# A change to a kernel

A Trainium2 kernel in raw Bass. Each change is traced through the code before it is run; then its result is given, and at the end why.

## The inputs

From the reference program:

~~~python
kernel_name = 'mk_flamingo_gated_d1_seqx_r4_f1eb8e'
~~~

The reference program's inputs, by name, type and shape:

~~~text
x: float32 [4, 1024, 256]
ctx_1024: float32 [4, 77, 256]
mask_Bx1xSxS2_if1: int32 [4, 1, 1024, 77]
g_xattn: float32 [1]
g_ffn: float32 [1]
L0_xattn_w_q: float32 [256, 256]
L0_xattn_b_q: float32 [256]
L0_xattn_w_k: float32 [256, 256]
L0_xattn_b_k: float32 [256]
L0_xattn_w_v: float32 [256, 256]
L0_xattn_b_v: float32 [256]
L0_xattn_w_o: float32 [256, 256]
L0_xattn_b_o: float32 [256]
L0_ffn_gate_w: float32 [4, 256]
L0_ffn_eg: float32 [4, 688, 256]
L0_ffn_eu: float32 [4, 688, 256]
L0_ffn_ed: float32 [4, 256, 688]
L0_ffn_sg: float32 [688, 256]
L0_ffn_su: float32 [688, 256]
L0_ffn_sd: float32 [256, 688]
~~~

## The kernel

This version passes the check below. Parts that the changes do not touch are left out, as marked.

~~~python
import concourse.bass as bass
from concourse import mybir
from contextlib import ExitStack
fp32 = mybir.dt.float32
f32r = mybir.dt.float32r
i32 = mybir.dt.int32
u8 = mybir.dt.uint8
ALU = mybir.AluOpType
ACT = mybir.ActivationFunctionType
AX = mybir.AxisListType
P = 128
B, S, H = 4, 1024, 256
SK = 77
NH, DH = 16, 16
N = B * S
NT = N // P
UT = 2
NU = NT // UT
UB = NU // B
# ... lines 20 to 24 left out
E = 4
EPS = 1e-5
TOPK = 2
FF = 688
FC = -(-FF // P)
FH = FF // 2
GU_CUTS = ((0, 512), (512, 1024), (1024, 2 * FF))
GUB = len(GU_CUTS)
FT = FF - (FC - 1) * P
# ... lines 34 to 40 stand in the diff
LAST_UP = (FC - 1) * P + LO_AT
SGU = LAST_UP + FT
FIRST = 4
LATE = (NU + 2 - FIRST) // 2
SB0 = 16512
SB1 = 229376
def value_pieces():
    for m in range(KC):
        for hh in range(HH):
            k = 0
            while k < SK:
                row = hh * SK + k
                n = min(SK - k, P - row % P)
                yield m, hh, k, k + n, m * CH + row // P, row % P
                k += n
class Home:
    def __init__(self, nc, at, end):
        self.nc, self.at, self.end = nc, at, end
    def sb(self, name, shape, dt=fp32):
        size = 4
        for n in shape[1:]:
            size *= n
        size = -(-size // 32) * 32
        assert self.at + size <= self.end, (name, self.at, size, self.end)
        t = self.nc.alloc_sbuf_tensor_at(name, shape, dt, offset=self.at)
        self.at += size
        return t
def flamingo(nc, x, ctx_in, mask, g_x, g_f, w_q, b_q, w_k, b_k, w_v, b_v, w_o, b_o,
# ... lines 69 to 76 left out
    AT = [SB0, SB0 + E * GU1 + GAP]
    AT += [AT[1] + E * GU1 + GAP]
    AT += [AT[2] + E * WD1]
    REST = AT[3] + E * WD1
# ... lines 81 to 84 left out
    rest = Home(nc, REST, SB1)
    ident = rest.sb("ident", [P, P])
    tgf = rest.sb("tgf", [P, 1])
    expert_of = rest.sb("expert_of", [1, NS], i32)
    slots = rest.sb("slots", [P, NS])
    slot_id = rest.sb("slot_id", [P, NS], i32)
    after = rest.at
# ... lines 92 to 104 left out
def attend_share_route(nc, v):
    ident, tgf, xf, out, AT, GU1, WD1, rest = (v[k] for k in ("ident", "tgf", "xf", "out", "AT", "GU1", "WD1", "rest"))
# ... lines 107 to 113 left out
    with st:
# ... lines 115 to 123 left out
        sb = Home(nc, AT[0], AT[0] + 3 * GU1).sb
# ... lines 125 to 128 left out
        sb = Home(nc, AT[1], AT[1] + 3 * GU1).sb
# ... lines 130 to 132 left out
        sb = Home(nc, AT[2], AT[2] + 3 * WD1).sb
        qT = [sb(f"qT_{s}", [P, 2, KC, UT * P], f32r) for s in ("hi", "lo")]
        kTs = [sb(f"kT_{s}", [P, KC, B * SK], f32r) for s in ("hi", "lo")]
        xnT = sb("xnT", [P, 2, KC, UT * P])
        sb = Home(nc, AT[3], AT[3] + 2 * WD1).sb
        vall = sb("vall", [SK, B, H])
        wq = sb("wq", [P, KC, H])
        wo = sb("wo", [P, KC, H])
        kT = sb("kT", [P, KC, B * SK])
        mask_in = sb("mask_in", [P, 2, UT, SK], i32)
        sb = Home(nc, AT[3] + 2 * WD1, AT[3] + 3 * WD1).sb
# ... lines 144 to 146 left out
        for k in range(2):
            sb = Home(nc, AT[k] + 2 * GU1, AT[k] + 3 * GU1).sb
            at_row.append(sb(f"at_row{k}", [P, EG, P], f32r))
            at_val.append(sb(f"at_val{k}", [P, EG, 3, NSP], f32r))
        sb = Home(nc, AT[2] + 2 * WD1, AT[2] + 3 * WD1).sb
        at_til = [sb(f"at_til{k}", [P, EG, NSP]) for k in range(2)]
        sb = rest.sb
        lg = sb("lg", [P, NT, E])
        th = sb("th", [P, 2, UT * P])
        ah = sb("ah", [P, 2, UT * P])
        pro = Home(nc, rest.at, rest.at + 6144)
        hid = sb("shid", [P, FC, UT * P])
        ctx_sb = pro.sb("ctx_sb", [SK, B, H])
        pro = Home(nc, rest.at, rest.at + 6144)
        hT = [sb("shT_hi", [P, FC, UT * P], f32r)]
        ctxT = pro.sb("ctxT", [P, KC, B * SK])
        wk = pro.sb("wk", [P, KC, H])
        pro = Home(nc, rest.at, rest.at + 5120)
# ... lines 165 to 168 left out
        pro = Home(nc, rest.at, rest.at + 4096)
# ... lines 170 to 182 left out
        blind = sb("blind", [P, 2, UT, SK], i32)
# ... lines 184 to 186 left out
        rinv = sb("rinv", [P, UT, NH])
        half = sb("half", [P, UT])
        epst = sb("epst", [P, UT])
        minus = sb("minus", [P, UT])
        bst = [sb(f"bst{k}", [P, UT, 6]) for k in range(2)]
# ... lines 192 to 207 stand in the diff
        eq = sb("eq", [P, NT, E])
        pick = [sb(f"pick{k}", [P, NT, E]) for k in range(TOPK)]
        sel = sb("sel", [P, NT, E])
        ttmp = sb("ttmp", [P, NT, E])
        cum = sb("cum", [P, E, NT])
        taken, top1, top2, den, one_row = (sb(n, [P, NT]) for n in ("taken", "top1", "top2", "den", "one_row"))
        total, base, count, padded, start = (sb(n, [P, E]) for n in ("total", "base", "count", "padded", "start"))
        padded_i = sb("padded_i", [P, E], i32)
        posf, row_f, til_f = (sb(n, [P, NE]) for n in ("posf", "row_f", "til_f"))
        pos_i, row_i, til_i = (sb(n, [P, NE], i32) for n in ("pos_i", "row_i", "til_i"))
        weight = sb("weight", [P, TOPK, NT])
        w_parts = [sb(f"w_{s}", [P, NE], f32r) for s in ("hi", "lo")]
        tile_at, te, hit = (sb(n, [1, NS]) for n in ("tile_at", "te", "hit"))
        spare = sb("spare", [P, NS])
# ... lines 222 to 227 left out
        s_x = [sem(f"s_x{k}") for k in range(XR)]
        s_x1st = [sem(f"s_x1st{k}") for k in range(XR)]
# ... lines 230 to 238 left out
        (s_bst1, s_mv1, s_ve1, s_pw1, s_rs1, s_xh, s_xb, s_xT, s_xTc, s_q, s_qhi, s_qlo, s_blind, s_S, s_cp, s_max,
         s_exp, s_rec, s_P, s_T, s_Tc, s_PV, s_oT, s_Wo, s_x1, s_bst2, s_mv2, s_ve2, s_pw2, s_rs2, s_xn, s_xnT,
         s_xnc, s_xnhi, s_xnlo, s_lg, s_lgc, s_F, s_th, s_ah, s_hid, s_hhi, s_hlo, s_hlast, s_D, s_y, s_wtr, s_whi,
         s_wlo) = (sem("m" + n) for n in (
             "s_bst1 s_mv1 s_ve1 s_pw1 s_rs1 s_xh s_xb s_xT s_xTc s_q s_qhi s_qlo s_blind s_S s_cp s_max "
             "s_exp s_rec s_P s_T s_Tc s_PV s_oT s_Wo s_x1 s_bst2 s_mv2 s_ve2 s_pw2 s_rs2 s_xn s_xnT "
# ... lines 245 to 253 left out
        VPIECES = sum(1 for _ in value_pieces())
# ... lines 255 to 257 left out
        PER = sum(len(groups[m]) for m in "gud")
        PIECES = NE // EG
        def has(n):
            return 0 <= n < NU
# ... lines 262 to 270 left out
        def fill(i):
# ... lines 272 to 274 left out
            if (i - FIRST) % 2:
                return {"A": ("F", n, 2), "B": ("F", n, 3), "C": ("F", n, 4), "D": ("F", n, 5)}
# ... lines 277 to 280 left out
        def w_group(w):
            if w < 8:
                kind, k, part = "gu"[w // 4], w // 2 % 2, w % 2
                return kind, k, 4 * part, 4 - 2 * part
# ... lines 285 to 297 left out
        def e_group(G):
            e, r = divmod(G, PER)
# ... lines 300 to 302 left out
        def matrix_of(G):
            e, r = divmod(G, PER)
            return 3 * e + (r // len(GU) if r < 2 * len(GU) else 2)
        def groups_before(q):
            return q // 3 * PER + q % 3 * len(GU)
        def raw_count(q):
            return sum((16 if i % 3 == 2 else 32) for i in range(q + 1) if i % 2 == q % 2)
        def e_part(G, s):
            e, kind, k, c0, cn = e_group(G)
            bank = p_s[:, G % 4, :]
            if kind == "d":
                return (ewd[s][:, e * FC + c0:e * FC + c0 + cn, :],
                        bank[:, 0:cn * H].rearrange("p (c h) -> p c h", h=H))
            o = 0 if kind == "g" else FF
# ... lines 317 to 335 stand in the diff
        AFTER_UNIT = {q: unit_of(groups_before(q - 1) - 1) for q in range(2, 3 * E)}
        TAILS_AT = [AFTER[PER * e + PER - 1] - 2 for e in range(E - 1)]
        def columns(g):
            return slice(g * EG, (g + 1) * EG)
        @block.sync
        def _(sp):
            def load_x(n):
                if n >= XR:
                    sp.wait_ge(s_x1st[n % XR], 16 * (n // XR))
                    sp.wait_ge(s_xn, n - XR + 1)
                sp.dma_start(xr[:, n % XR, :, :], x_u[:, n, :, :]).then_inc(s_x[n % XR], 16)
# ... lines 347 to 357 stand in the diff
                                 allow_slow_non_contiguous=True).then_inc(s_vblk[b % 2], 16)
            def store_x1(n):
                sp.wait_ge(s_x1, n + 1)
                sp.dma_start(x1_d[n], xr[:, n % XR, :, :].rearrange("p t h -> p (t h)")).then_inc(s_x1st[n % XR], 16)
            def store_xn(n):
                sp.wait_ge(s_xn, n + 1)
# ... lines 364 to 371 left out
            def load_x1(n):
                sp.wait_ge(s_x1st[n % XR], 16 * (n // XR + 1))
# ... lines 374 to 378 left out
            def expert_matrix(q):
                if q < 2:
                    sp.wait_ge(s_wtr, PER)
# ... lines 382 to 386 left out
            load_x(0)
# ... lines 388 to 390 left out
            load_x(1)
# ... lines 392 to 394 left out
            for k, kind in enumerate("gu"):
                src = v["s" + kind]
                sp.dma_start(raw[k][:, 0:(FC - 1) * H].rearrange("p (c h) -> p c h", h=H),
                             src[0:full, :].rearrange("(c p) h -> p c h", p=P)).then_inc(s_sraw[kind], 16)
                sp.dma_start(raw[k][0:FT, (FC - 1) * H:FC * H], src[full:FF, :]).then_inc(s_sraw[kind], 16)
# ... lines 400 to 406 stand in the diff
            sp.wait_ge(s_z, 1)
# ... lines 408 to 417 stand in the diff
                odd = (i - FIRST) % 2
                if i == FIRST:
                    load_rows(1)
                    expert_matrix(0)
                    expert_matrix(1)
# ... lines 423 to 429 left out
                    load_x1(n + 1)
                if has(i - 2):
                    store_xnT(i - 2)
                if i == FIRST - 2:
                    load_rows(0)
# ... lines 435 to 440 stand in the diff
                if has(n + 1):
                    load_rows(n + 1)
                for q in range(2, 3 * E):
                    if AFTER_UNIT[q] == n:
                        expert_matrix(q)
# ... lines 446 to 457 left out
        def _(pool):
            def rstd(n, k, s_mv, s_ve, s_pw, s_rs, s_used):
# ... lines 460 to 462 left out
                pool.tensor_tensor(rs[k][:, par, :], mv[k][:, par, :, 1], epst[:, :], ALU.add).then_inc(s_ve, 1)
                pool.tensor_tensor(nb[k][:, par, :], mv[k][:, par, :, 0], minus[:, :], ALU.mult).then_inc(s_ve, 1)
# ... lines 465 to 467 left out
                pool.tensor_tensor(nb[k][:, par, :], nb[k][:, par, :], rs[k][:, par, :], ALU.mult).then_inc(s_rs, 1)
            def rstd1(n):
                rstd(n, 0, s_mv1, s_ve1, s_pw1, s_rs1, s_xh)
            def rstd2(n):
                rstd(n, 1, s_mv2, s_ve2, s_pw2, s_rs2, s_xn)
            def residual_bias(n):
# ... lines 474 to 476 left out
                u = xr[:, n % XR, :, :]
                pool.tensor_tensor(u, u, bog[:, :].unsqueeze(1).broadcast_to([P, UT, H]), ALU.add).then_inc(s_xb, 1)
            def normalise(n, j):
# ... lines 480 to 482 left out
                pool.tensor_tensor(pr_, pr_, rinv[:, t, m * HH:(m + 1) * HH].unsqueeze(2).broadcast_to([P, HH, SK]),
                                   ALU.mult).then_inc(s_P, 1)
            def key_block(b, s, m, done):
                return pool.tensor_tensor(
                    kblk[s][:, b % 2, m * HW:(m + 1) * HW].rearrange("p (h k) -> p h k", h=HH),
                    kTs[s][:, m, b * SK:(b + 1) * SK].unsqueeze(1).broadcast_to([P, HH, SK]),
                    own[:, :].unsqueeze(2).broadcast_to([P, HH, SK]), ALU.mult).then_inc(done, 1)
            def xn_lo(n):
                pool.wait_ge(s_xnhi, n + 1)
                pool.wait_ge(s_xin[n % 2], 16 * (n // 2 + 1))
                wait(pool, s_F, FC * (n - 1))
                pool.tensor_tensor(xns[1][:, n % 2, :, :], xin[:, n % 2, :, :], xns[0][:, n % 2, :, :],
                                   ALU.subtract).then_inc(s_xnlo, 1)
# ... lines 496 to 533 left out
            def tails(e):
                q = 3 * e + 2
                pool.wait_ge(s_raw[q % 2], raw_count(q))
                if e == 0:
                    pool.wait_ge(s_wtr, PER)
                else:
                    pool.wait_ge(s_etr, PER * e)
                src = raw[q % 2][:, 0:KC * FF].rearrange("p (c i) -> p c i", i=FF)[:, :, FF - FT:FF]
# ... lines 542 to 547 stand in the diff
                pool.affine_select(out=below[:, :], in_=below[:, :], compare_op=ALU.is_gt, fill=0.0, base=0,
                                   pattern=[[1, P]], channel_multiplier=-1).then_inc(s_consts, 1)
                for k in range(TOPK):
                    pool.iota(ids[:, k, :], pattern=[[P, NT]], base=-N, channel_multiplier=1,
                              allow_small_or_imprecise_dtypes=True).then_inc(s_iota, 1)
                pool.iota(iota_row[:, :], pattern=[[1, P]], base=0, channel_multiplier=0,
                          allow_small_or_imprecise_dtypes=True).then_inc(s_iota, 1)
                pool.iota(iota_til[:, :], pattern=[[1, NSP]], base=0, channel_multiplier=0,
                          allow_small_or_imprecise_dtypes=True).then_inc(s_iota, 1)
                pool.iota(row_at[:, :], pattern=[[0, 1]], base=0, channel_multiplier=1,
                          allow_small_or_imprecise_dtypes=True).then_inc(s_iota, 1)
                pool.iota(tile_at_i[:, :], pattern=[[P, NS]], base=0, channel_multiplier=0).then_inc(s_iota, 1)
            def step(i):
                n = (i - FIRST) // 2
# ... lines 562 to 569 stand in the diff
                    rstd2(i - 2)
                if has(i):
                    normalise(i, 0)
                if i >= FIRST and odd:
                    h_lo(n, 0)
                    h_lo(n, 1)
# ... lines 576 to 581 left out
                if i % UB in (1, 2) and i // UB + 1 < B:
                    b = i // UB + 1
                    wait(pool, s_S, 4 * UB * (b - 1))
                    for m in range(KC):
                        key_block(b, i % UB - 1, m, s_kbnext)
                if has(i):
                    normalise(i, 2)
                if i >= FIRST and odd:
                    h_lo(n, 3)
                    h_lo(n, 4)
                if i >= FIRST - 1 and odd:
                    xn_lo(n + 1)
                if has(i):
# ... lines 595 to 600 stand in the diff
                pool.wait_ge(s_til, g + 1)
                if g >= 2:
                    pool.wait_ge(s_spread, g - 1)
                pool.wait_ge(s_iota, 6)
                pool.tensor_tensor(at_val[g % 2][:, :, 0, :], at_til[g % 2][:, :, :],
                                   id_cols[:, columns(g)].unsqueeze(2).broadcast_to(shape), ALU.mult).then_inc(s_vid, 1)
                pool.tensor_tensor(at_val[g % 2][:, :, 2, :], at_til[g % 2][:, :, :],
                                   w_parts[1][:, columns(g)].unsqueeze(2).broadcast_to(shape),
                                   ALU.mult).then_inc(s_vlo, 1)
            def extra(k):
                g, r = divmod(k - ONE_HOT, 4)
                if 0 <= g < PIECES and r == 1:
                    values(g)
                for e in range(E - 1):
                    if TAILS_AT[e] == k:
                        tails(e)
            for n in range(LATE, NU):
                k = 7 * (n - LATE)
                extra(k)
                extra(k + 1)
                extra(k + 2)
# ... lines 622 to 631 stand in the diff
                h_lo(n, 4)
            tails(E - 1)
        @block.scalar
        def _(act):
            def normed(n):
                par = n % 2
                act.wait_ge(s_rs1, n + 1)
                wait(act, s_xT, n)
                for t in range(UT):
                    last = act.activation(xh[:, t, :], xr[:, n % XR, t, :], ACT.Identity,
                                          bias=nb[0][:, par, t:t + 1], scale=rs[0][:, par, t:t + 1])
                last.then_inc(s_xh, 1)
            def normed_2(n):
                par = n % 2
                act.wait_ge(s_rs2, n + 1)
                wait(act, s_xnT, n - 1)
                wait(act, s_xnst[par], 16 * (n // 2))
                for t in range(UT):
                    last = act.activation(xn[:, par, t, :], xr[:, n % XR, t, :], ACT.Identity,
                                          bias=nb[1][:, par, t:t + 1], scale=rs[1][:, par, t:t + 1])
                last.then_inc(s_xn, 1)
# ... lines 653 to 694 left out
            def xn_hi(n):
                act.wait_ge(s_xin[n % 2], 16 * (n // 2 + 1))
                wait(act, s_F, FC * (n - 1))
                act.activation(xns[0][:, n % 2, :, :], xin[:, n % 2, :, :], ACT.Copy).then_inc(s_xnhi, 1)
# ... lines 699 to 710 left out
            def w_hi(w):
# ... lines 712 to 717 left out
                else:
                    for dst, src in w_pieces(swgu[0], k, "gu".index(kind), c0, cn, bank):
                        last = act.activation(dst, src, ACT.Copy)
                last.then_inc(s_whi, 1)
            def e_hi(G):
# ... lines 723 to 727 left out
                if G == 2 * PER:
                    act.wait_ge(s_spread, PIECES)
# ... lines 730 to 732 left out
                if G == LAST3:
                    act.wait_ge(s_F, FC * NU)
                if G == LAST3 + 2 * len(GU):
                    act.wait_ge(s_D, NU)
                dst, src = e_part(G, 0)
                act.activation(dst, src, ACT.Copy).then_inc(s_ehi, 1)
# ... lines 739 to 756 left out
            def step(i):
# ... lines 758 to 775 left out
                    h_hi(n, 0)
                    h_hi(n, 1)
                if has(i):
                    exps(i, 1, 0, HH // 2)
                if f and odd:
# ... lines 781 to 792 stand in the diff
                    h_hi(n, 2)
                if f:
                    gate(n, 4 if odd else 1)
                if has(i - 2):
                    xn_copy(i - 2)
# ... lines 798 to 813 left out
                if i >= FIRST - 1 and odd:
                    xn_hi(n + 1)
# ... lines 816 to 825 left out
            def weigh():
                act.wait_ge(s_p, 1)
                act.activation(pr[:, :, :], ex[:, :, :], ACT.Exp).then_inc(s_ex, 1)
# ... lines 829 to 833 left out
            for n in range(LATE, NU):
                k = 7 * (n - LATE)
                gate(n, 0)
                extra(k)
                gate(n, 1)
                extra(k + 1)
                extra(k + 2)
# ... lines 841 to 852 stand in the diff
                gate(n, 5)
                h_hi(n, 4)
                extra(k + 6)
                h_hi(n, 5)
            for G in range(LAST3, PER * E):
                e_hi(G)
        @block.vector
        def _(dve):
# ... lines 861 to 871 left out
            def stats_1(n):
                dve.wait_ge(s_x[n % XR], 16 * (n // XR + 1))
                wait(dve, s_rs1, n - 1)
                settle()
                stats(n, xr[:, n % XR, :, :], 0, s_bst1, s_mv1)
            def attended(n):
                slot = xr[:, n % XR, :, :]
                dve.wait_ge(s_Wo, n + 1)
                dve.wait_ge(s_xb, n + 1)
                nc.vector.scalar_tensor_tensor(out=slot, in0=cols(p_m[:, :]), scalar=tgx[:, :], in1=slot,
                                               op0=ALU.mult, op1=ALU.add).then_inc(s_x1, 1)
            def stats_2(n):
                slot = xr[:, n % XR, :, :]
# ... lines 885 to 888 left out
            def q_lo(n):
                dve.wait_ge(s_qhi, n + 1)
                for m in range(KC):
                    last = nc.vector.scalar_tensor_tensor(
                        out=qT[1][:, n % 2, m, :], in0=p_m[:, m * UT * P:(m + 1) * UT * P], scalar=bq[:, m:m + 1],
                        in1=qT[0][:, n % 2, m, :], op0=ALU.add, op1=ALU.subtract)
# ... lines 895 to 899 left out
            def half_max(n, j):
# ... lines 901 to 911 left out
                nc.vector.tensor_reduce(negmax[:, t, m * HH:(m + 1) * HH].rearrange("p (n h) -> p n h", h=4), sc,
                                        AX.X, ALU.max, negate=True).then_inc(s_max, 1)
# ... lines 914 to 918 left out
            def inner(n, c):
# ... lines 920 to 925 left out
                nc.vector.scalar_tensor_tensor(out=ah[0:r, c % 2, :], in0=th[0:r, c % 2, :], scalar=1.0,
                                               in1=bank[0:r, 0:UT * P], op0=ALU.add, op1=ALU.mult).then_inc(s_ah, 1)
# ... lines 928 to 930 left out
                nc.vector.tensor_tensor(hid[0:r, c, :], up, ah[0:r, c % 2, :], ALU.mult).then_inc(s_hid, 1)
# ... lines 932 to 935 left out
            def result(n):
# ... lines 937 to 941 left out
                nc.vector.scalar_tensor_tensor(out=yout[:, n % 2, :, :], in0=cols(d_bank(n)[:, :]),
                                               scalar=tgfh[:, :], in1=x1in[:, n % 2, :, :], op0=ALU.mult,
                                               op1=ALU.add).then_inc(s_y, 1)
            def w_lo(w):
# ... lines 946 to 951 left out
                else:
                    j = "gu".index(kind)
                    for (dst, src), (hi, _) in zip(w_pieces(swgu[1], k, j, c0, cn, bank),
                                                   w_pieces(swgu[0], k, j, c0, cn, bank)):
                        last = nc.vector.tensor_tensor(dst, src, hi, ALU.subtract)
                last.then_inc(s_wlo, 1)
            def e_lo(G):
                dve.wait_ge(s_ehi, G + 1)
                dst, src = e_part(G, 1)
                nc.vector.tensor_tensor(dst, src, e_part(G, 0)[0], ALU.subtract).then_inc(s_elo, 1)
            def key_hi(m):
                nc.vector.tensor_tensor(
                    kblk[0][:, 0, m * HW:(m + 1) * HW].rearrange("p (h k) -> p h k", h=HH),
                    kTs[0][:, m, 0:SK].unsqueeze(1).broadcast_to([P, HH, SK]),
                    own[:, :].unsqueeze(2).broadcast_to([P, HH, SK]), ALU.mult).then_inc(s_kbhi, 1)
# ... lines 967 to 972 left out
            for k in range(KC):
                dve.wait_ge(s_ctxps, k + 1)
                nc.vector.tensor_copy(ctxT[:, k, :], p_s[:, k, 0:B * SK]).then_inc(s_ctxT, 1)
            stats_1(0)
            dve.wait_ge(s_bias, 48)
            for m in range(KC):
                dve.wait_ge(s_kps, m + 1)
                nc.vector.tensor_scalar(kT[:, m, :], p_s[:, 2 + m, 0:B * SK], bk[:, m:m + 1], DH ** -0.5,
                                        ALU.add, ALU.mult).then_inc(s_kT, 1)
# ... lines 982 to 989 left out
            for k in range(2):
                dve.wait_ge(s_vps, k + 1)
                nc.vector.tensor_tensor(vall[:, 2 * k:2 * k + 2, :], cols(p_f[k][0:SK, :]),
                                        bv[:, :].unsqueeze(1).broadcast_to([SK, 2, H]), ALU.add).then_inc(s_vall, 1)
            stats_1(1)
            dve.wait_ge(s_tg, 2)
            nc.vector.tensor_scalar(bog[:, :], bog[:, :], tgx[:, :], None, ALU.mult).then_inc(s_bog, 1)
            nc.vector.tensor_scalar(tgfh[:, :], tgf[:, :], 0.5, None, ALU.mult).then_inc(s_tgh, 1)
# ... lines 998 to 1045 left out
            for i in range(NU + 2):
                step(i)
            chain = [0]
            def link(ins):
                chain[0] += 1
                ins.then_inc(s_route, 1)
# ... lines 1052 to 1061 stand in the diff
            def below_top():
                dve.wait_ge(s_lgc, NU)
                dve.wait_ge(s_xn, NU)
                for k in range(XR):
                    dve.wait_ge(s_x1st[k], 16 * len(range(k, NU, XR)))
                link(nc.vector.tensor_reduce(top1[:, :], lg[:, :, :], AX.X, ALU.max))
                tt(ex[:, :, :], lg[:, :, :], top1[:, :].unsqueeze(2).broadcast_to(wide), ALU.subtract).then_inc(s_p, 1)
            def probabilities():
                dve.wait_ge(s_ex, 1)
                link(nc.vector.tensor_reduce(den[:, :], pr[:, :, :], AX.X, ALU.add))
# ... lines 1072 to 1088 stand in the diff
                nc.vector.tensor_copy(total[:, :], cum[:, :, NT - 1]).then_inc(s_tot, 1)
            def shares():
                link(tt(den[:, :], top1[:, :], top2[:, :], ALU.add))
# ... lines 1092 to 1103 stand in the diff
                link(nc.vector.tensor_copy(padded_i[:, :], count[:, :]))
# ... lines 1105 to 1120 stand in the diff
                link(ts(row_i[:, :], pos_i[:, :], P - 1, None, ALU.bitwise_and))
                link(nc.vector.tensor_copy(til_f[:, :], til_i[:, :]))
                link(nc.vector.tensor_copy(row_f[:, :], row_i[:, :]))
            def experts_of_tiles():
                dve.wait_ge(s_iota, 6)
                link(nc.vector.tensor_copy(tile_at[:, :], tile_at_i[:, :]))
                link(ts(te[:, :], tile_at[:, :], start[0:1, 1:2], None, ALU.is_ge))
                for e in range(2, E):
                    link(ts(hit[:, :], tile_at[:, :], start[0:1, e:e + 1], None, ALU.is_ge))
                    link(tt(te[:, :], te[:, :], hit[:, :], ALU.add))
                link(nc.vector.tensor_copy(expert_of[:, :], te[:, :]))
            hot = [P, EG, NSP]
            def places(g):
                if g >= 2:
                    dve.wait_ge(s_spread, g - 1)
                    dve.wait_ge(s_vid, g - 1)
                    dve.wait_ge(s_vlo, g - 1)
                if g == 0:
                    for k in range(2):
# ... lines 1140 to 1145 stand in the diff
                dve.wait_ge(s_til, g + 1)
                tt(at_val[g % 2][:, :, 1, :], at_til[g % 2][:, :, :],
                   w_parts[0][:, columns(g)].unsqueeze(2).broadcast_to(hot), ALU.mult).then_inc(s_val, 1)
            def table():
                dve.wait_ge(s_spread, PIECES)
                ts(spare[:, :], p_m[:, 0:NS], 0.0, row_at[:, :], ALU.is_equal, ALU.mult).then_inc(s_table, 1)
                nc.vector.tensor_copy(slots[:, :], p_m[:, NSP:NSP + NS]).then_inc(s_table, 1)
                dve.wait_ge(s_table, 2)
                nc.vector.scalar_tensor_tensor(out=slot_id[:, :], in0=p_m[:, 0:NS], scalar=float(N), in1=spare[:, :],
                                               op0=ALU.add, op1=ALU.add).then_inc(s_table, 1)
                tt(slots[:, :], p_m[:, 2 * NSP:2 * NSP + NS], slots[:, :], ALU.add).then_inc(s_table, 1)
            def extra(k):
                for G in groups_after(k):
# ... lines 1159 to 1188 stand in the diff
                inner(n, 0)
                last_lo(n - 1)
                extra(k)
                inner(n, 1)
                extra(k + 1)
# ... lines 1194 to 1204 left out
            for G in range(LAST3, LAST3 + 2 * len(GU)):
                e_lo(G)
            result(NU - 1)
            for G in range(LAST3 + 2 * len(GU), PER * E):
                e_lo(G)
        @block.tensor
        def _(pe):
# ... lines 1212 to 1227 left out
            def scores(n, j):
                t, m = j % 2, j // 2
                b = n // UB
# ... lines 1231 to 1256 left out
            def prob_v(n):
                b = n // UB
# ... lines 1259 to 1276 left out
            def xn_T(n):
                pe.wait_ge(s_xn, n + 1)
# ... lines 1279 to 1292 left out
            def gate_up(n, c):
                if c == 0:
                    pe.wait_ge(s_xnlo, n + 1)
                    if n == 0:
                        pe.wait_ge(s_wlo, PER)
# ... lines 1298 to 1316 left out
            def down(n):
# ... lines 1318 to 1321 left out
                for t in range(UT):
                    at = slice(t * P, (t + 1) * P)
                    for c in range(FC - 1):
                        for q, (x, w) in enumerate(PASSES):
                            nc.tensor.matmul(bank[:, t * H:(t + 1) * H], hT[x][:, c, at], swd[w][:, c, :],
                                             start=(c == 0 and q == 0), stop=False)
                    for w in range(2):
                        last = nc.tensor.matmul(bank[:, t * H:(t + 1) * H], hT[0][:, FC - 1, at], swd[w][:, FC - 1, :],
# ... lines 1330 to 1354 left out
            def e_T(G):
                e, kind, k, c0, cn = e_group(G)
                q = matrix_of(G)
                if G < 4:
                    pe.wait_ge(s_exp, 4 * NU)
                else:
                    pe.wait_ge(s_elo, G - 3)
                bank = p_s[:, G % 4, :]
                pe.wait_ge(s_raw[q % 2], raw_count(q))
                for c in range(c0, c0 + cn):
                    r = min(P, FF - c * P)
                    if kind == "d":
                        if c == FC - 1:
                            pe.wait_ge(s_tail, 2 * e + 4)
                        for kk in range(KC):
                            src = tail[:, kk, :] if c == FC - 1 else raw[q % 2][:, kk * FF + c * P:kk * FF + (c + 1) * P]
                            last = nc.tensor.transpose(bank[:, (c - c0) * H + kk * P:(c - c0) * H + (kk + 1) * P],
                                                       src, ident[:, :])
                    else:
                        last = nc.tensor.transpose(bank[:, (c - c0) * P:(c - c0) * P + r],
                                                   raw[q % 2][0:r, c * H + k * P:c * H + (k + 1) * P], ident[0:r, 0:r])
                last.then_inc(s_etr, 1)
            pe.wait_ge(s_id, 2)
            pe.wait_ge(s_ctx, 16)
            for k in range(KC):
                for b in range(B):
# ... lines 1381 to 1385 left out
            for m in range(KC):
                for k in range(KC):
                    last = nc.tensor.matmul(p_s[:, 2 + m, 0:B * SK], wk[:, k, m * P:(m + 1) * P], ctxT[:, k, :],
# ... lines 1389 to 1398 left out
            for b in range(B):
# ... lines 1400 to 1411 left out
            def step(i):
# ... lines 1413 to 1428 left out
                filler(f.get("B"))
# ... lines 1430 to 1461 left out
            def spread(g):
                pe.wait_ge(s_row, g + 1)
                pe.wait_ge(s_val, g + 1)
                pe.wait_ge(s_vid, g + 1)
                pe.wait_ge(s_vlo, g + 1)
                if g == 0:
                    pe.wait_ge(s_lgc, NU)
                for c in range(EG):
                    last = nc.tensor.matmul(p_m[:, 0:3 * NSP], at_row[g % 2][:, c, :],
                                            at_val[g % 2][:, c, :, :].rearrange("p k j -> p (k j)"),
                                            start=(g == 0 and c == 0), stop=(g == PIECES - 1 and c == EG - 1))
                last.then_inc(s_spread, 1)
# ... lines 1474 to 1480 stand in the diff
                    spread(g)
                if k >= 7 * (NU - LATE) - 4:
                    e_T(LAST3 + k - 7 * (NU - LATE) + 4)
            for n in range(LATE, NU):
                k = 7 * (n - LATE)
                gate_up(n, 0)
                extra(k)
                gate_up(n, 1)
                extra(k + 1)
                down(n - 1)
                extra(k + 2)
                gate_up(n, 2)
                extra(k + 3)
                gate_up(n, 3)
                extra(k + 4)
                gate_up(n, 4)
                extra(k + 5)
                gate_up(n, 5)
                extra(k + 6)
            down(NU - 1)
            for G in range(LAST3 + 4, PER * E):
                e_T(G)
def feed_forward(nc, v):
    ident, wgu, wd, expert_of, slots, slot_id = (v[k] for k in (
        "ident", "wgu", "wd", "expert_of", "slots", "slot_id"))
    xn_d, out = v["xn_d"], v["out"]
    st = ExitStack()
    with st:
        sb = Home(nc, v["after"], SB1).sb
# ... lines 1510 to 1517 left out
        get_at, add_at = ([sb(f"{n}_at{k}", [P, 1], i32) for k in range(2)] for n in ("get", "add"))
# ... lines 1519 to 1532 left out
        def tiles(eng, step):
            for j in range(2):
                step(j, j)
            with eng.Fori(1, (NS - 1) // 2) as h:
                for k in range(2):
                    step(2 * h + k, k)
            for j in range((NS - 1) // 2 * 2, NS):
# ... lines 1540 to 1547 left out
        def _(pool):
# ... lines 1549 to 1555 left out
            def add(j, k):
# ... lines 1557 to 1562 left out
                pool.indirect_dma_start(out, bass.IndirectOffsetOnAxis(add_at[k][:, :], 0),
                                        yout[k][:, :], None, compute_op=ALU.add).then_inc(s_add, 16)
# ... lines 1565 to 1567 left out
            for j in range(2):
                gather(j + 3, 1 - j)
                add(j, j)
            with pool.Fori(1, (NS - 3) // 2) as h:
                for k in range(2):
                    gather(2 * h + k + 3, 1 - k)
                    add(2 * h + k, k)
            for j in range((NS - 3) // 2 * 2, NS):
                if j + 3 < NS:
                    gather(j + 3, 1 - j % 2)
                add(j, j % 2)
            pool.wait_ge(s_add, 16 * NS)
        @block.scalar
        def _(act):
# ... lines 1582 to 1587 left out
            def step(j, k):
                last = isinstance(j, int) and j == NS - 1
# ... lines 1590 to 1600 left out
        def _(dve):
# ... lines 1602 to 1606 left out
            def result(j, k):
                dve.wait_ge(s_y, j + 1)
                wait(dve, s_add, 16 * (j - 1))
                nc.vector.tensor_scalar(yout[k][:, :], p_y[:, 0:H], slots[:, bass.ds(j, 1)], None,
                                        ALU.mult).then_inc(s_yo, 1)
            x_lo(0)
            def step(j, k):
                last = isinstance(j, int) and j == NS - 1
                dve.wait_ge(s_sil, j + 1)
                wait(dve, s_hT, j)
                nc.vector.tensor_tensor(hid[:, 0:FF], p_gu[:, FF:2 * FF], sil[:, :], ALU.mult).then_inc(s_hid, 1)
                nc.vector.tensor_tensor(hid[:, (FC - 1) * P + LO_AT:(FC - 1) * P + LO_AT + FT],
                                        p_gu[:, 2 * FF - FT:2 * FF], sil[:, FF - FT:FF], ALU.mult).then_inc(s_dup, 1)
# ... lines 1620 to 1630 left out
            result(NS - 1, (NS - 1) % 2)
        @block.tensor
        def _(pe):
# ... lines 1634 to 1677 left out
            def step(j, k):
                fixed = isinstance(j, int)
                gate_up(j, expert(k))
                if not (fixed and j == NS - 1):
# ... lines 1682 to 1684 left out
                if not (fixed and j == NS - 1):
# ... lines 1686 to 1688 left out
            down(NS - 1, expert((NS - 1) % 2))
# ... lines 1690 to 1692 left out
def kernel(**inputs):
# ... lines 1694 to 1706 left out
    return r.results[0]["out_rows"][0:N].reshape(B, S, H)
~~~

## The check

Each version is built for the chip and then run in the instruction-level simulator with its race detector on. The run must end, and the outputs must be finite and agree with the reference within bounds. A version can fail by a data race, a semaphore race, a deadlock, NaN or inf, wrong values, a read of memory that it has not written, or a refusal by the build. The simulator fills memory that was never written with NaN and refuses most reads of bytes that still belong to an earlier tile.

## Change 1, to the kernel above

~~~diff
--- before.py
+++ after.py
@@ -34,7 +34,7 @@
 LO_AT = P // 2
 NS = (N * TOPK + E * (P - 1)) // P
 PASSES = ((0, 0), (0, 1), (1, 0))
-XR = 5
+XR = 6
 NE = N * TOPK // P
 EG = 8
 NSP = NS + 1
@@ -192,16 +192,16 @@
         mv = [sb(f"mv{k}", [P, 2, UT, 2]) for k in range(2)]
         rs = [sb(f"rs{k}", [P, 2, UT]) for k in range(2)]
         nb = [sb(f"nb{k}", [P, 2, UT]) for k in range(2)]
+        row_at = sb("row_at", [P, 1])
+        tile_at_i = sb("tile_at_i", [1, NS], i32)
+        over = Home(nc, rest.at, rest.at + XR * UT * H * 4)
+        xr = sb("xr", [P, XR, UT, H])
+        sb = over.sb
         below = sb("below", [P, P])
         ones = sb("ones", [P, P])
         iota_row = sb("iota_row", [P, P])
         iota_til = sb("iota_til", [P, NSP])
         ids = sb("ids", [P, TOPK, NT])
-        row_at = sb("row_at", [P, 1])
-        tile_at_i = sb("tile_at_i", [1, NS], i32)
-        over = Home(nc, rest.at, rest.at + XR * UT * H * 4)
-        xr = sb("xr", [P, XR, UT, H])
-        sb = over.sb
         ex = sb("ex", [P, NT, E])
         pr = sb("pr", [P, NT, E])
         left = sb("left", [P, NT, E])
@@ -317,19 +317,22 @@
             w = min((c0 + cn) * P, FF) - c0 * P
             return ewgu[s][:, e * KC + k, o + c0 * P:o + c0 * P + w], bank[:, 0:w]
         LAST3 = PER * (E - 1)
-        ONE_HOT = 16
+        ONE_HOT = 25
+        TABLE = ONE_HOT + 4 * PIECES + 1
         def groups_after(k):
-            early = {2: (0, 2), 5: (2, 4), 7: (4, 6), 9: (6, 8), 11: (8, 9), 13: (9, 10), 15: (10, 11)}
+            early = {2: (0, 1), 5: (1, 3), 9: (3, 5), 12: (5, 6), 15: (6, 8), 18: (8, 9), 21: (9, 11)}
             if k in early:
                 return range(*early[k])
             g, r = divmod(k - ONE_HOT, 4)
-            if 0 <= g < PIECES and r >= 2:
+            if 0 <= g < PIECES:
                 at = PER + g + min(g, 3)
-                if r == 2:
+                if r == 0 and g < 3:
                     return range(at, at + 1)
-                return range(at + 1, at + 2) if g < 3 else range(0)
+                if r == 3:
+                    return range(at + (g < 3), at + (g < 3) + 1)
+                return range(0)
             k -= ONE_HOT + 4 * PIECES
-            return range(2 * PER + k, 2 * PER + k + 1) if 0 <= k < PER else range(0)
+            return range(2 * PER + 2 * k, 2 * PER + min(2 * k + 2, PER)) if 0 <= 2 * k < PER else range(0)
         AFTER = {G: k for k in range(7 * (NU - LATE)) for G in groups_after(k)}
         def unit_of(G):
             return LATE + AFTER[G] // 7 if G in AFTER else NU
@@ -347,11 +350,11 @@
             def load_mask(n):
                 wait(sp, s_blind, n - 1)
                 sp.dma_start(mask_in[:, n % 2, :, :], mask_u[:, n, :, :]).then_inc(s_mask[n % 2], 16)
-            def place_values(b):
+            def place_values(b, part, parts):
                 sp.wait_ge(s_vall, 2)
                 sp.wait_ge(s_vzero, 1)
                 wait(sp, s_PV, UB * (b - 1))
-                for m, hh, k0, k1, c, r0 in value_pieces():
+                for m, hh, k0, k1, c, r0 in list(value_pieces())[part::parts]:
                     h = m * HH + hh
                     sp.dma_start(vblk[r0:r0 + k1 - k0, b % 2, c, hh * DH:(hh + 1) * DH],
                                  vall[k0:k1, b, h * DH:(h + 1) * DH],
@@ -400,7 +403,7 @@
             sp.dma_start(wo[:, :, :], v["w_o"].rearrange("(c p) d -> p c d", p=P)).then_inc(s_wo, 16)
             for n in range(2, 4):
                 load_x(n)
-            place_values(0)
+            place_values(0, 0, 1)
             sp.wait_ge(s_wtr, 4)
             sp.dma_start(raw[0][:, 0:KC * FF].rearrange("p (c i) -> p c i", i=FF),
                          v["sd"].rearrange("(c p) i -> p c i", p=P)).then_inc(s_sraw["d"], 16)
@@ -408,10 +411,8 @@
             sp.dma_start(v["xn_d"][N:N + P, :], zeros[:, :]).then_inc(s_init, 16)
             sp.dma_start(out[N:N + P, :], zeros[:, :]).then_inc(s_init, 16)
             def step(i):
-                if i > 0 and i % UB == 1 and i // UB + 1 < B:
-                    place_values(i // UB + 1)
-                if i >= 2 and has(i + 2):
-                    load_x(i + 2)
+                if i >= 1 and has(i + 3):
+                    load_x(i + 3)
                 if has(i + 2):
                     load_mask(i + 2)
                 n = (i - FIRST) // 2
@@ -435,6 +436,8 @@
                     load_x1(0)
                 if i == FIRST - 1:
                     load_x1(1)
+                if i > 0 and (i - 1) // UB + 1 < B:
+                    place_values((i - 1) // UB + 1, (i - 1) % UB, UB)
             for i in range(NU + 2):
                 step(i)
             for n in range(LATE, NU):
@@ -542,6 +545,9 @@
                 pool.tensor_copy(tail[:, :, 0:FT], src).then_inc(s_tail, 1)
                 pool.tensor_copy(tail[:, :, LO_AT:LO_AT + FT], src).then_inc(s_tail, 1)
             def route_consts():
+                pool.wait_ge(s_xn, NU)
+                for k in range(XR):
+                    pool.wait_ge(s_x1st[k], 16 * len(range(k, NU, XR)))
                 pool.memset(below[:, :], 1.0).then_inc(s_pool, 1)
                 pool.memset(ones[:, :], 1.0).then_inc(s_consts, 1)
                 pool.wait_ge(s_pool, 1)
@@ -562,8 +568,6 @@
                 odd = (i - FIRST) % 2
                 if i == 1:
                     down_tail()
-                if i == 2:
-                    route_consts()
                 if has(i + 1):
                     residual_bias(i + 1)
                 if has(i - 2):
@@ -595,6 +599,7 @@
                     normalise(i, 3)
             for i in range(NU + 2):
                 step(i)
+            route_consts()
             id_cols = ids[:, :, :].rearrange("p k t -> p (k t)")
             def values(g):
                 shape = [P, EG, NSP]
@@ -622,10 +627,10 @@
                 h_lo(n, 0)
                 extra(k + 3)
                 h_lo(n, 1)
+                if has(n + 1):
+                    xn_lo(n + 1)
                 extra(k + 4)
                 h_lo(n, 2)
-                if has(n + 1):
-                    xn_lo(n + 1)
                 extra(k + 5)
                 h_lo(n, 3)
                 extra(k + 6)
@@ -781,12 +786,12 @@
                     gate(n, 3)
                 if has(i + 1):
                     q_hi(i + 1)
+                if has(i - 2):
+                    normed_2(i - 2)
                 if has(i):
                     exps(i, 1, HH // 2, HH)
                 if has(i - 1):
                     t_copy(i - 1, 2)
-                if has(i - 2):
-                    normed_2(i - 2)
                 for w in weights_in(i)[2:4]:
                     w_hi(w)
                 if f and odd:
@@ -841,12 +846,12 @@
                 h_hi(n, 0)
                 gate(n, 2)
                 h_hi(n, 1)
+                if has(n + 1):
+                    xn_hi(n + 1)
                 extra(k + 3)
                 gate(n, 3)
                 h_hi(n, 2)
                 extra(k + 4)
-                if has(n + 1):
-                    xn_hi(n + 1)
                 gate(n, 4)
                 h_hi(n, 3)
                 extra(k + 5)
@@ -1052,10 +1057,11 @@
                 dve.wait_ge(s_route, chain[0])
             tt, ts = nc.vector.tensor_tensor, nc.vector.tensor_scalar
             wide = [P, NT, E]
-            def first_of(dst, values, top):
+            def equal_to(dst, values, top):
                 link(tt(eq[:, :, :], values, top[:, :].unsqueeze(2).broadcast_to(wide), ALU.is_equal))
                 link(nc.vector.tensor_copy(dst[:, :, 0], eq[:, :, 0]))
                 link(nc.vector.tensor_copy(taken[:, :], eq[:, :, 0]))
+            def first_of(dst):
                 for e in range(1, E):
                     link(tt(dst[:, :, e], eq[:, :, e], taken[:, :], ALU.is_gt))
                     link(tt(taken[:, :], taken[:, :], eq[:, :, e], ALU.max))
@@ -1072,17 +1078,14 @@
                 link(nc.vector.reciprocal(den[:, :], den[:, :]))
                 link(tt(pr[:, :, :], pr[:, :, :], den[:, :].unsqueeze(2).broadcast_to(wide), ALU.mult))
                 link(nc.vector.tensor_reduce(top1[:, :], pr[:, :, :], AX.X, ALU.max))
-            def first_choice():
-                first_of(pick[0], pr[:, :, :], top1)
             def without_first():
                 link(ts(left[:, :, :], pick[0][:, :, :], -2.0, None, ALU.mult))
                 link(tt(left[:, :, :], left[:, :, :], pr[:, :, :], ALU.add))
                 link(nc.vector.tensor_reduce(top2[:, :], left[:, :, :], AX.X, ALU.max))
-            def second_choice():
-                first_of(pick[1], left[:, :, :], top2)
-            def rank():
+            def chosen():
                 link(tt(sel[:, :, :], pick[0][:, :, :], pick[1][:, :, :], ALU.add))
                 link(nc.vector.memset(one_row[:, :], 1.0))
+            def ranks():
                 for e in range(E):
                     link(nc.vector.tensor_tensor_scan(cum[:, e, :], one_row[:, :], sel[:, :, e], 0.0,
                                                       ALU.mult, ALU.add))
@@ -1092,12 +1095,13 @@
                 link(ts(den[:, :], den[:, :], 1e-20, None, ALU.add))
                 link(nc.vector.reciprocal(den[:, :], den[:, :]))
                 link(ts(den[:, :], den[:, :], tgf[:, :], None, ALU.mult))
+            def weights():
                 link(tt(weight[:, 0, :], top1[:, :], den[:, :], ALU.mult))
                 link(tt(weight[:, 1, :], top2[:, :], den[:, :], ALU.mult))
                 w_cols = weight[:, :, :].rearrange("p k t -> p (k t)")
                 link(nc.vector.tensor_copy(w_parts[0][:, :], w_cols))
                 link(tt(w_parts[1][:, :], w_cols, w_parts[0][:, :], ALU.subtract))
-            def starts():
+            def counts():
                 dve.wait_ge(s_base, 1)
                 link(nc.vector.tensor_copy(base[:, :], p_t[:, 0:E]))
                 link(ts(count[:, :], p_t[:, E:2 * E], float(P - 1), None, ALU.add))
@@ -1105,16 +1109,17 @@
                 link(ts(padded_i[:, :], padded_i[:, :], P.bit_length() - 1, P.bit_length() - 1,
                         ALU.arith_shift_right, ALU.logical_shift_left))
                 link(nc.vector.tensor_copy(padded[:, :], padded_i[:, :]))
+            def starts():
                 link(nc.vector.memset(start[:, 0:1], 0.0))
                 for e in range(1, E):
                     link(tt(start[:, e:e + 1], start[:, e - 1:e], padded[:, e - 1:e], ALU.add))
                 link(tt(base[:, :], base[:, :], start[:, :], ALU.add))
                 link(ts(base[:, :], base[:, :], -1.0, None, ALU.add))
-            def positions():
+            def numbered():
                 link(tt(cum[:, :, :], cum[:, :, :], base[:, :].unsqueeze(2).broadcast_to([P, E, NT]), ALU.add))
-                for k in range(TOPK):
-                    link(tt(ttmp[:, :, :], pick[k][:, :, :], cum[:, :, :].rearrange("p e t -> p t e"), ALU.mult))
-                    link(nc.vector.tensor_reduce(posf[:, k * NT:(k + 1) * NT], ttmp[:, :, :], AX.X, ALU.add))
+            def position(k):
+                link(tt(ttmp[:, :, :], pick[k][:, :, :], cum[:, :, :].rearrange("p e t -> p t e"), ALU.mult))
+                link(nc.vector.tensor_reduce(posf[:, k * NT:(k + 1) * NT], ttmp[:, :, :], AX.X, ALU.add))
             def tiles_and_rows():
                 link(nc.vector.tensor_copy(pos_i[:, :], posf[:, :]))
                 link(ts(til_i[:, :], pos_i[:, :], P.bit_length() - 1, None, ALU.arith_shift_right))
@@ -1140,6 +1145,7 @@
                         dve.wait_ge(s_xtst[k], 16 * (NU // 2))
                 tt(at_til[g % 2][:, :, :], iota_til[:, :].unsqueeze(1).broadcast_to(hot),
                    til_f[:, columns(g)].unsqueeze(2).broadcast_to(hot), ALU.is_equal).then_inc(s_til, 1)
+            def rows_at(g):
                 tt(at_row[g % 2][:, :, :], iota_row[:, :].unsqueeze(1).broadcast_to([P, EG, P]),
                    row_f[:, columns(g)].unsqueeze(2).broadcast_to([P, EG, P]), ALU.is_equal).then_inc(s_row, 1)
             def shares_at(g):
@@ -1159,30 +1165,48 @@
                     e_lo(G)
                 if k == 0:
                     below_top()
+                if k == 1:
                     probabilities()
-                if k == 1:
-                    first_choice()
                 if k == 3:
+                    equal_to(pick[0], pr[:, :, :], top1)
+                if k == 4:
+                    first_of(pick[0])
+                if k == 6:
                     without_first()
-                if k == 4:
-                    second_choice()
-                if k == 6:
-                    rank()
+                if k == 7:
+                    equal_to(pick[1], left[:, :, :], top2)
                 if k == 8:
+                    first_of(pick[1])
+                if k == 10:
+                    chosen()
+                if k == 11:
+                    ranks()
+                if k == 13:
                     shares()
-                if k == 10:
+                if k == 14:
+                    weights()
+                if k == 16:
+                    counts()
+                if k == 17:
                     starts()
-                if k == 12:
-                    positions()
-                if k == 14:
+                if k == 19:
+                    numbered()
+                    position(0)
+                if k == 20:
+                    position(1)
+                if k == 22:
                     tiles_and_rows()
+                if k == 24:
                     experts_of_tiles()
                 g, r = divmod(k - ONE_HOT, 4)
-                if 0 <= g < PIECES and r == 0:
-                    places(g)
-                if 0 <= g < PIECES and r == 1:
-                    shares_at(g)
-                if k == ONE_HOT + 4 * PIECES:
+                if 0 <= g < PIECES:
+                    if r == 0:
+                        places(g)
+                    if r == 1:
+                        rows_at(g)
+                    if r == 2:
+                        shares_at(g)
+                if k == TABLE:
                     table()
             for n in range(LATE, NU):
                 k = 7 * (n - LATE)
@@ -1474,7 +1498,7 @@
             def extra(k):
                 for G in groups_after(k):
                     e_T(G)
-                if k == 8:
+                if k == 13:
                     bases()
                 g, r = divmod(k - ONE_HOT, 4)
                 if 0 <= g < PIECES and r == 3:
~~~

### Trace

Step 1, the hunks in order.
- `XR` 5 to 6: `xr` slots, `s_x`, `s_x1st` lists, and the `over` size.
- `row_at`, `tile_at_i` stay in `rest`; `below`, `ones`, `iota_row`, `iota_til`, `ids` move into `over`, the bytes of `xr`.
- `ONE_HOT` 16 to 25, new `TABLE`, new `groups_after`: the expert-group schedule for PE, ACT, DVE and the SP matrix loads.
- `place_values` is cut into parts; the prologue call becomes `(0, 0, 1)`; the step calls move to the end of `step`.
- `load_x(i + 2)` from i=2 becomes `load_x(i + 3)` from i=1.
- Pool: `route_consts` gains waits on `s_xn` and `s_x1st` and moves after the steps; `xn_lo` moves earlier in the late loop.
- ACT: `normed_2` and `xn_hi` move earlier.
- DVE: the routing is cut into more pieces at new k values; `rows_at` is split from `places`.
- PE: `bases` moves from k=8 to k=13.

Step 2, space. `xr` is 6·2·256·4 = 12288 bytes per partition, up 2048. The moved tensors take 512·3 + 288 + 256 = 2080 (NS = 8700//128 = 67, NSP = 68). `rest` therefore shrinks by 32 bytes. Inside `over`: nine 512-byte tensors give 4608; five [P,NT] give 640; six [P,E] give 192; six [P,NE] give 1536; `weight` 256; `w_parts` 512; four NS-wide give 1152. That is 8896, and with 2080 it is 10976, below 12288. Lines 222 to 227 are left out, but 1312 bytes remain. No fault is visible here.

Step 3, `xr` slots. `load_x(n)` with n = i+3 waits for `s_x1st[n % 6]` ≥ 16·(n//6) and `s_xn` ≥ n−5. At i=1 n=4 and at i=2 n=5, with no wait. At i=3 n=6 it waits for the store of unit 0 and `s_xn` ≥ 1, the same unit (i−3) that the earlier form waited for. The last is i=12, n=15. Units 0 to 3 come from the prologue, so each is loaded once. Closed by `if n >= XR:` and its two waits.

Step 4, constants over `xr`. Could `below` be written while `xr` is still read? Pool now waits for `s_xn` ≥ 16, and per slot for `16 * len(range(k, NU, XR))`: 3 stores for k = 0..3, 2 for k = 4, 5. `normed_2` reads `xr` and raises `s_xn`; the x1 stores raise `s_x1st`. Both kinds of late reader are covered. DVE's route tensors are behind the same waits in `below_top`. Six `s_iota` increments remain, and `experts_of_tiles` at k=24 waits for 6 before `places(0)` at k=25 and `rows_at(0)` at k=26. Ordered.

Step 5, `place_values`. UB = 16//4 = 4. Steps 1..4 give b=1, parts 0..3; steps 5..8 give b=2; steps 9..12 give b=3; at 13 the test 4<4 fails. `[part::parts]` covers every piece exactly once. At i=5, b=2 waits for `s_PV` ≥ 4, the end of batch 0. Whether SP's other waits in step 4 can precede PE's `prob_v(4)` in a cycle depends on lines 423 to 429 and 1430 to 1461, which are left out. Left undecided.

Step 6, `groups_after` by hand. NU=16, FIRST=4, LATE=7, so the late loop has 9 units and k = 0..62. FC=6 and KC=2; the parts of 4 and 2 chunks give 4 groups each for g and u, and two 256-column chunks per bank give 3 for d, so PER=11. The earlier `early` table ending at 11 agrees. PIECES = 64/8 = 8.
Early: groups 0..10 at k = 2..21. Middle: g=0 gives 11 (k=25) and 12 (k=28); g=1 gives 13, 14; g=2 gives 15, 16; g=3..7 give 17..21, the last at k=56. Tail: k' = k−57 yields 22+2k' and the next: k=57: 22, 23; 58: 24, 25; 59: 26, 27; 60: 28, 29; 61: 30, 31; 62: 32. Every group appears once, below LAST3 = 33.

Step 7, who else issues groups at those k? PE's `extra` also has `if k >= 7 * (NU - LATE) - 4: e_T(LAST3 + k - 7 * (NU - LATE) + 4)`, unchanged. 7·9−4 = 59, so k=59 issues `e_T(33)`, k=60 `e_T(34)`, k=61 `e_T(35)`, k=62 `e_T(36)`. In the earlier schedule the tail was one group per k from 48 to 58, so 32 came just before 33. Now PE's program order at k=59 is `e_T(26)`, `e_T(27)`, `e_T(33)`, and only then 28, 29, 34 at k=60. Can `e_T(33)` start?

Step 8, following it. `e_T(G)` for G≥4 does `pe.wait_ge(s_elo, G - 3)`: G=33 needs `s_elo` ≥ 30. `s_elo` rises by one per `e_lo`, which DVE issues in increasing order. At DVE's k=59 the groups are 26 and 27, giving a count of 28. The next, `e_lo(28)` and `e_lo(29)`, belong to `extra(60)`, and each does `dve.wait_ge(s_ehi, G + 1)`. `e_hi(28)` reads bank 28 % 4 = 0 of `p_s`, filled by `e_T(28)`. That transpose sits in PE's `extra(60)`, behind `e_T(33)` and `gate_up(15, 3)`. The wait lines of `e_hi` (723 to 727) are left out, but the source bank of group 28 is produced only there.

Step 9, does another route raise `s_elo` to 30? The loops over LAST3 in DVE and ACT come after the late loop. DVE's `inner(15, 3)` consumes `gate_up(15, 3)`, which PE issues after `extra(59)`; so DVE cannot finish unit 15 while PE stands at `e_T(33)`. Further, `e_T(33)` waits on `s_raw[1]` for `raw_count(9)`; matrix 9 shares `raw[1]` with matrix 7, whose groups are 26..29 (22+4 to 22+7), and groups 28 and 29 have not been transposed yet. That load cannot properly come before `e_T(29)` either. PE waits for DVE, and DVE and ACT wait for PE. The cycle holds on every schedule, since it is made by program order on one queue.

Step 10, the remaining places. `TABLE` = 25+32+1 = 58, and `spread(7)` is at k = 25+28+3 = 56, so `table` at 58 follows it. `bases` at PE k=13 follows `ranks` at DVE k=11, and `counts` at k=16 waits for `s_base`. `equal_to` writes `dst[:, :, 0]`, and `first_of` reads `eq` one k later with nothing rewriting `eq` between (3/4 and 7/8). `xn_hi` and `xn_lo` of n+1 keep their own waits on `s_F` ≥ 6n, met by `gate_up(n-1)`. `normed_2` moved ahead of `exps` waits for `s_rs2` from Pool; the surrounding DVE order is left out.

Step 11, weighing. Space, the overlay and the routing order close on printed lines; the `place_values` placement stays undecided. The tail of `groups_after` now runs to k=62 and overlaps the unchanged PE lines from k=59, putting `e_T(33)` ahead of 28..32, whose results its `s_elo` ≥ 30 wait requires. The forecast is that the tensor queue stops there for ever.

Verdict before the run: it deadlocks (chance of passing: 4 in 100).

### Result

The version deadlocked.

~~~text
DeadlockException: Deadlock detected!
simulate(): machine quiescent with 6 timeline(s) still parked — deadlock:
  Core 0: ACT waits for PE, PE waits for DVE, DVE waits for ACT.
  The program has branches, so an instruction said to be still to come may never run.
  Core 0: ACT is stuck at I-3492 (EventSemaphore, just before kernel.py:708): ms_F (Sem201) is 93 and must be >= 94. PE I-9267 (Matmult, kernel.py:1336) would add 1, but comes 17 instructions after I-9249, where PE is stuck; 2 more instructions would add to it.
  Core 0: PE is stuck at I-9249 (EventSemaphore, just before kernel.py:1398): s_elo (Sem216) is 28 and must be >= 30. DVE I-5452 (TensorTensor, kernel.py:966) would add 1, but comes 3 instructions after I-5447, where DVE is stuck; 15 more instructions would add to it.
  Core 0: DVE is stuck at I-5447 (TensorScalarPtr, kernel.py:931): ms_th (Sem202) is 93 and must be >= 94. ACT I-3493 (Activation, kernel.py:708) would add 1, but comes 1 instruction after I-3492, where ACT is stuck; 2 more instructions would add to it.
  Core 0: PL is stuck at I-1461 (EventSemaphore, just before kernel.py:502): ms_hhi (Sem205) is 92 and must be >= 93. ACT I-3496 (Activation, kernel.py:715) would add 1, but comes 3 instructions after I-3492, where ACT is stuck; 3 more instructions would add to it.
  Core 0: SP is stuck at I-630 (DMACopy, kernel.py:102): s_etr (Sem214) is 28 and must be >= 30. PE I-9253 (Matmult, kernel.py:1398) would add 1, but comes 4 instructions after I-9249, where PE is stuck; 15 more instructions would add to it.
~~~

## Trying a fix

Steps 7 to 9 found it: PE I-9249 is `e_T(33)` at k=59, needing `s_elo` 30 against 28; DVE, ACT, PL and SP wait behind it. The four `LAST3` transposes must follow group 32; k=62 keeps them before `down(NU - 1)`.

~~~diff
--- before.py
+++ after.py
@@ -1504,6 +1504,7 @@
                 if 0 <= g < PIECES and r == 3:
                     spread(g)
-                if k >= 7 * (NU - LATE) - 4:
-                    e_T(LAST3 + k - 7 * (NU - LATE) + 4)
+                if k == 7 * (NU - LATE) - 1:
+                    for G in range(LAST3, LAST3 + 4):
+                        e_T(G)
             for n in range(LATE, NU):
                 k = 7 * (n - LATE)
~~~

At k=62 the order becomes 32, 33, 34, 35, 36, and the waits need `s_elo` 30 to 33. DVE supplies 32 by k=61 and the last at k=62, after `e_T(32)`. The count still joins the final loop at `LAST3 + 4`; no space changes. Matrix 9 needs `s_etr` 30, reached at k=60. The risk is a left-out wait in the last unit, or a race that the stop hid; neither looks likely. Chance of passing: 86 in 100.

The patched version passed the check.

The run confirms that the cycle is gone and that no second fault hid behind it in the simulator; the patched version was not run on a chip. The wait on `s_elo` with `G - 3` alone makes 33 follow 29, and only 36 needs 32 by it. The count `s_etr` asks for more: each `e_T` adds one without naming its group, so if 33 were issued before 32, the count could reach 33 before group 32 had read `raw[0]`. By the form of SP's wait for matrix 9 (30 in the message), 33 is the count that lets matrix 10 overwrite `raw[0]`; that wait line is left out. The patch cures the fault by keeping the groups in ascending order. With 32 at k=62, groups 33 to 35 no longer stand between `gate_up(15, 2)` and `gate_up(15, 5)`. The left-out waits were named as a risk.

## Why change 1 failed

The rule comes from the code: a wait on PE's in-order queue also holds back the work behind it, so whatever on that queue must satisfy that wait, directly or through another engine, has to be issued first. In the earlier kernel the tail ran one group per k from 48 to 58, so 32 preceded 33. The Trainium skill, on its page "Debugging Trainium Hangs", counts unsatisfiable semaphore waits among the causes of hangs, so a chip would hang too (not run).

The trace in hindsight. Steps 7 to 9 decided it, and the message's SP line bears out the `raw[1]` remark of step 9. Recounted, one clause is false: step 11 says that the wait `s_elo` ≥ 30 requires the results of 28..32, but of these it requires only 28 and 29, as step 8 has it. The verdict does not rest on that. Step 5's doubt about `place_values` rested on left-out lines; the message parks nothing there, and the patched version passes with that placement unchanged. Step 8 left the unseen waits of `e_hi` open, but the data path of group 28 made that harmless.

To carry over. When a schedule table is stretched to later slots, list every other line that issues the same sequence at fixed slots, and check that on the in-order queue each item's wait (here `G - 3`) can be met with only the items issued before it, and that a count of items (here `s_etr`) still stands for the same items.
